# A change to a kernel

A Trainium2 kernel in Tile. Each change is traced through the code before it is run; then its result is given, and at the end why.

## The inputs

From the reference program:

~~~python
kernel_name = 'mk_gnn_preln_d1_gnn_r8_1a4c0d'
_drawn_inputs = setup_inputs
def setup_inputs(seed: int=0):
    np.random.seed(seed)
    _w = jnp.asarray
    def _rec_inputs():
        import jax
        import jax.numpy as jnp
        _gk = jax.random.key(seed)
        x = -0.0005121 + 1.001 * jax.random.normal(jax.random.fold_in(_gk, 1), (6250, 64), jnp.float32)
        _s = jax.random.randint(jax.random.fold_in(_gk, 2), (100000,), 0, 6250, jnp.int32)
        _d = jax.random.randint(jax.random.fold_in(_gk, 3), (100000,), 0, 6250, jnp.int32)
        _loop = jnp.arange(6250, dtype=jnp.int32)
        src = jnp.concatenate([_s, _d, _loop])
        dst = jnp.concatenate([_d, _s, _loop])
        _o = jnp.argsort(dst, stable=True)
        src = src[_o]
        dst = dst[_o]
        edge_attr_64 = -8.16379e-05 + 0.999858 * jax.random.normal(jax.random.fold_in(_gk, 12), (206250, 64), jnp.float32)
        return (x, src, dst, edge_attr_64)
    x, src, dst, edge_attr_64 = _rec_inputs()
    def _L0_gnn_setup():
        import jax, jax.numpy as jnp
        import numpy as np
        N_NODES = 6250
        N_EDGES = 200000
        HID = 64
        key = jax.random.key(seed)
        ks = jax.random.split(key, 8)
        node_feat = jax.random.normal(ks[0], (N_NODES, HID), dtype=jnp.float32)
        edge_feat = jax.random.normal(ks[1], (N_EDGES, HID), dtype=jnp.float32)
        src = jax.random.randint(ks[2], (N_EDGES,), 0, N_NODES, dtype=jnp.int32)
        dst = jax.random.randint(ks[3], (N_EDGES,), 0, N_NODES, dtype=jnp.int32)
        s1 = 1.0 / np.sqrt(HID)
        s2 = 1.0 / np.sqrt(2 * HID)
        W1 = jax.random.uniform(ks[4], (HID, 2 * HID), jnp.float32, -s1, s1)
        b1 = jax.random.uniform(ks[5], (2 * HID,), jnp.float32, -s1, s1)
        W2 = jax.random.uniform(ks[6], (2 * HID, HID), jnp.float32, -s2, s2)
        b2 = jax.random.uniform(ks[7], (HID,), jnp.float32, -s2, s2)
        return {'node_feat': node_feat, 'edge_feat': edge_feat, 'src': src, 'dst': dst, 'W1': W1, 'b1': b1, 'W2': W2, 'b2': b2}
    _L0_gnn_all = _L0_gnn_setup()
    _L0_gnn_in = {k: v for k, v in _L0_gnn_all.items() if k in ('W1', 'b1', 'W2', 'b2')}
    del _L0_gnn_all
    return {'x': x, 'src': src, 'dst': dst, 'edge_attr_64': edge_attr_64, 'L0_gnn_W1': _L0_gnn_in['W1'], 'L0_gnn_b1': _L0_gnn_in['b1'], 'L0_gnn_W2': _L0_gnn_in['W2'], 'L0_gnn_b2': _L0_gnn_in['b2']}
def setup_inputs(seed=0):
    import zlib
    import numpy as np
    out = dict(_drawn_inputs(seed))
    spreads = {}
    factors = {'L0_gnn_b1': 7.07, 'L0_gnn_b2': 3.761}
    for name, (base, spread) in spreads.items():
        noise = np.random.default_rng([zlib.crc32(name.encode()), seed]).standard_normal(out[name].shape)
        drawn = base * np.exp(spread * noise) if base else spread * noise
        out[name] = jnp.asarray(drawn.astype(out[name].dtype))
    for name, factor in factors.items():
        out[name] = (out[name] * factor).astype(out[name].dtype)
    return out
~~~

## The kernel

This version passes the check below. Parts that the changes do not touch are left out, as marked.

~~~python
import struct
from contextlib import ExitStack
import concourse.bass as bass
import concourse.tile as tile
from concourse import mybir
from concourse.bass import ds
from concourse.masks import make_identity
from concourse._compat import with_exitstack
F32 = mybir.dt.float32
BF16 = mybir.dt.bfloat16
I32 = mybir.dt.int32
I16 = mybir.dt.int16
# ... lines 13 to 16 left out
OP = mybir.AluOpType
AX = mybir.AxisListType
PSUM = bass.MemoryType.PSUM
P = 128
N = 6250
E = 206250
D = 64
HID = 128
EPS = 1e-5
NP = 126
J = 8
G = -(-E // (P * J))
# ... lines 29 to 39 left out
QP = 32
# ... lines 41 to 44 left out
GP = 20
GA = G - GP
EA = GA * P * J
JL = 4
assert (E - (G - 1) * P * J) <= P * JL and J % JL == 0
HI = 49
LO_BITS = 7
DST_BITS = 13
V = 3
SLOTS = 127
NX = 14
BT = 84
BN = V * BT
NW = 23
SB = 6
ST = 6
STEPS = BT // ST
FRESH = 8
# ... lines 63 to 77 stand in the diff
LAST_CHUNKS = ((4, 4), (8, 8))
HOT_AT = (3, 6, 10)
LAST_HOT_AT = (2, 5)
TAKE = 0
PLACE = 3
GROUPS = (1, 3)
LAST_GROUPS = (1, 5)
LAYERS = {11: 2}
LAST_LAYERS = {1: 2, 4: 2, 7: 2}
BY_VECTOR = 24
BTL = 56
PAIR = 2 * ST
WPC = 64
# ... lines 91 to 95 left out
FAR = 16383
# ... lines 97 to 100 left out
NT = -(-NC // RC)
L1 = 256
NR = GN * P * J // L1 // P
Q1 = 64
QA = Q1 + P
assert Q1 % 32 == 0 and Q1 + 96 <= GA < QA
DUMP = N + 2
A8 = 8
WS = 4
WL = 2
WE = 4
MARK = 0x4300
DIGIT_BITS = 0x4200
ONE = 0x3c
TOP = 0x60
HOTS = 3
ROWS = 2
EB = 36
HT = 18
R = 7 * EB
assert EB % HT == 0 and HT % ST == 0 and 32 * WS == P and 32 * WL >= HI and STEPS % 2 == 0 and FRESH % 2 == 0
# ... lines 122 to 127 left out
NEED_P = N - 31 * GP - 6
OPENING_US = 25.0
QUIET_GATHERS = 8
def four_bytes(byte):
    return struct.unpack("<f", bytes([byte] * 4))[0]
@with_exitstack
def gnn_kernel(ctx: ExitStack, tc: tile.TileContext, x, src_t, dst_t, dst_g, edge, w1, b1, w2, b2, out):
# ... lines 135 to 140 left out
    assert max(pairs) == NP and 2 * sum(pairs) == N
    def nodes(b):
        return start[b + 1] - start[b]
    def columns_of_block(b):
        return BN if b < NW - 1 else BTL * V
    def block_of(n):
        b = min(n // STEPS, NW - 1)
        return b, n - b * STEPS
    consts = ctx.enter_context(tc.tile_pool(name="consts", bufs=1))
    dram = ctx.enter_context(tc.tile_pool(name="dram", bufs=1, space=bass.MemoryType.DRAM))
    ps = ctx.enter_context(tc.tile_pool(name="ps", bufs=2, space=PSUM))
    work = ctx.enter_context(tc.tile_pool(name="work", bufs=2))
    small = ctx.enter_context(tc.tile_pool(name="small", bufs=1))
    table = dram.tile([HI * P, D], F32, name="table")
    packed = dram.tile([QA * P * J, 1], I32, name="packed")
    packed_1 = dram.tile([(Q1 + 1) * P * J, 1], I32, name="packed_1")
    agg = consts.tile([P, ACOLS], F32, name="sums")
    kq = consts.tile([P, 2, R, 2, 2], BF16, name="kq")
# ... lines 159 to 164 stand in the diff
    pr = pools[0].__enter__()
    order = tc.manual_schedule()
    order.__enter__()
# ... lines 168 to 173 stand in the diff
    nc.sync.dma_start(dstn[:Q1 + 1, 0], dst_rows[:Q1 + 1])
    firstp_i = pr.tile([1, GP + GA % 2], I32, name="firstp_i")
    nc.scalar.dma_start(firstp_i.rearrange("o (q h k) -> o q h k", h=2, k=1),
# ... lines 177 to 183 stand in the diff
        queue.dma_start(xl[:, h0:h1, :], x[h0 * P:h1 * P, :].rearrange("(h l) d -> l h d", l=P))
    nc.sync.dma_start(xl[:N % P, HI - 1, :], x[N - N % P:, :])
    load_x(0, nc.sync)
    load_x(1, nc.sync)
    zero = small.tile([P, 1], F32, name="zero")
    nc.vector.memset(zero, 0.0)
    starts = small.tile([1, NT * RC], F32, name="starts")
    nc.vector.memset(starts, 0.0)
    ones = consts.tile([P, P], F32, name="ones")
    nc.vector.memset(ones, 1.0)
    onesb = small.tile([P, P], BF16, name="onesb")
    nc.vector.memset(onesb, 1.0)
    minus = pr.tile([P, P], BF16, name="minus")
# ... lines 197 to 203 stand in the diff
                             bias=float(FAR << DST_BITS))
    parts = [(0, Q1), (Q1, GA)]
    srcf = src.bitcast(F32)
    pts = {}
    def src_turn(k):
        a, z = parts[k]
        nc.scalar.activation(srcf[:, a * J:z * J], src[:, a * J:z * J], AF.Copy)
        pts[k] = ps.tile([P, J, P], F32, tag="pc", name="psrc")
        for j in range(J):
            nc.tensor.transpose(pts[k][:z - a, j, :], srcf.rearrange("p (g j) -> p g j", j=J)[:, a:z, j], ident)
    HW = V * P
# ... lines 215 to 223 left out
    shift = consts.tile([P, 2 * P], F32, name="shift")
# ... lines 225 to 227 left out
    iota = consts.tile([P, WR], F32, name="iota")
    nc.gpsimd.iota(iota, pattern=[[1, WR]], base=0, channel_multiplier=0,
                   allow_small_or_imprecise_dtypes=True)
    iota_a = consts.tile([P, A8], BF16, name="iota_a")
    nc.gpsimd.iota(iota_a, pattern=[[4, A8]], base=P, channel_multiplier=0,
                   allow_small_or_imprecise_dtypes=True)
    iota_w = consts.tile([P, WE], BF16, name="iota_w")
# ... lines 235 to 237 left out
    for k, of in enumerate((1.0 - W, 0.5, WQ - 0.5)):
        nc.gpsimd.memset(edge_w[:, k:k + 1], of)
    needed = small.tile([1, GP], F32, name="needed")
    nc.gpsimd.iota(needed, pattern=[[31, GP]], base=NEED_P, channel_multiplier=0,
# ... lines 242 to 244 left out
    begins_i = pr.tile([P, NC], I32, name="begins_i")
# ... lines 246 to 254 left out
    select = consts.tile([P, W], F32, name="select")
    nc.gpsimd.memset(select, 1.0)
    for q in range(JQ):
        part = select[q * QP:(q + 1) * QP, :]
        nc.gpsimd.affine_select(part, part, pattern=[[1, W]], compare_op=OP.is_equal, fill=0.0, base=-QS[q],
                                channel_multiplier=-1)
        nc.gpsimd.affine_select(part, part, pattern=[[0, W]], compare_op=OP.is_ge, fill=0.0, base=WQ - 1,
# ... lines 262 to 265 left out
    squares_at, rows_at = 0, HI * D
    junk_at = rows_at + 8 * L1
    stat_at = rows_at + 11 * L1
    assert stat_at + 4 * HI + IC <= ACOLS and junk_at + L1 // 2 <= stat_at
# ... lines 270 to 272 left out
    nc.vector.tensor_tensor(from_hw, firsts.unsqueeze(2).to_broadcast([P, NR, IC + 1]),
                            iota_hw.unsqueeze(1).to_broadcast([P, NR, IC + 1]), op=OP.is_ge)
# ... lines 275 to 279 left out
    nc.vector.tensor_tensor(in_hw, from_hw[:, :, :IC], from_hw[:, :, 1:], op=OP.subtract)
    less = pr.tile([P, NR, P], BF16, tag="less", name="less")
    nc.vector.tensor_tensor(less, rest.unsqueeze(2).to_broadcast([P, NR, P]),
                            iota_v.unsqueeze(1).to_broadcast([P, NR, P]), op=OP.is_lt)
# ... lines 284 to 291 left out
    row_i = agg[:, stat_at + 4 * HI:stat_at + 4 * HI + IC].bitcast(I32)
# ... lines 293 to 302 left out
    identb = consts.tile([P, P], BF16, name="identb")
# ... lines 304 to 308 left out
    nc.gpsimd.memset(limit[:, :4], float(Q1 * P * J))
    nc.gpsimd.memset(limit[:, 4:], float(EA))
    first = small.tile([P, IC, 2], F32, name="first")
    first_i = small.tile([P, IC], I32, name="first_i")
    rows_of = {}
    def fetch_row(i):
        at = rows_at + i % 7 * L1 if i < 14 else rows_at + 7 * L1
        rows_of[i] = agg[:, at:at + L1].bitcast(I32)
        gather(rows_of[i], dst_g.rearrange("q h (r k) -> (q h r) k", k=L1), row_i[:, i:i + 1])
    def seek(i0, n):
        for i in range(i0, i0 + n):
            nc.scalar.activation(agg[:, junk_at:junk_at + L1 // 2].bitcast(BF16), rows_of[i], AF.Sign,
                                 bias=nhalf[:, i:i + 1], accum_out=first[:, i, 1:2])
# ... lines 322 to 326 left out
    rel = consts.tile([P, NT * RC, JQ, JP], BF16, name="rel")
    dst_p = consts.tile([P, GP, J], I32, name="dst_p")
    rel_p = dst_p.bitcast(F32)
    base_i = consts.tile([1, GP], I32, name="base_i")
    row2 = small.tile([P, GP], F32, name="row2")
    starts_i = small.tile([1, NC], I32, name="starts_i")
    cols = small.tile([P, NT + 1], F32, name="cols")
    cols_i = small.tile([P, NT], I32, name="cols_i")
    known = {}
    def chunk_starts(c0, c1, tag="po", bufs=1):
# ... lines 337 to 341 left out
        known["s", c0] = px
    def chunk_rows(c0, c1):
        px = known.pop(("s", c0))
        s = starts[:, c0:c1]
        nc.vector.tensor_scalar(s, px[:1, :c1 - c0], float(G * P * J - CE), None, op0=OP.min)
        nc.vector.tensor_copy(starts_i[:, c0:c1], s)
    def chunk_quarters(t0, t1):
# ... lines 349 to 351 left out
        nc.vector.tensor_tensor(quarters, starts[:, t0 * RC:t1 * RC].unsqueeze(2).to_broadcast([1, n, JQ]),
                                row_e.unsqueeze(1).to_broadcast([1, n, JQ]), op=OP.add)
        known["q", t0] = quarters
    def chunk_column(px, t, of):
        nc.tensor.matmul(px[:, t:t + 1], of.rearrange("o c q -> o (c q)"), ones[0:1, 0:1], start=True, stop=True)
    def chunk_columns(t0, t1):
        if ("t", t0) not in known:
            known["t", t0] = ps.tile([P, NT + 1], F32, tag="po", name="pcols", bufs=1)
        quarters = known.pop(("q", t0))
        for t in range(t0, t1):
            chunk_column(known["t", t0], t, quarters[:, (t - t0) * RC:(t - t0 + 1) * RC, :])
    def chunk_numbers():
        known["t", 0] = ps.tile([P, NT + 1], F32, tag="po", name="pcols", bufs=1)
        chunk_column(known["t", 0], NT, row_n)
    def chunk_index(t0, t1):
        px = known.pop(("t", t0))
# ... lines 368 to 371 left out
    pvs = {}
    dsts = {}
    def fetch_dst(t):
        dsts[t] = late.tile([P, CQ], I32, tag="dstq", bufs=2, name="dstq")
        gather(dsts[t], dst_g.rearrange("q h (k o) -> (q h k) o", o=1), cols_i[:, t:t + 1])
    def chunk_nodes(t):
        dst = dsts.pop(t)
        relq = dst.bitcast(F32)
        nc.vector.tensor_scalar(relq, dst, cols[:, NT:], float(CN * RC * t), op0=OP.subtract, op1=OP.subtract)
        nc.vector.scalar_tensor_tensor(relq, iota_q, cols[:, t:t + 1], relq, op0=OP.subtract, op1=OP.max)
        known["n", t] = relq
    def chunk_turn(t):
        relq = known.pop(("n", t)).rearrange("r (p k) -> r k p", k=JP)
        pt = ps.tile([P, JP, P], F32, tag="po", name="pdst", bufs=1)
        for k in range(JP):
            nc.tensor.transpose(pt[:, k, :], relq[:, k, :], ident)
        nc.scalar.activation(rel[:, t * RC:(t + 1) * RC].rearrange("p c q k -> p (c q) k"),
                             pt.rearrange("p k r -> p r k"), AF.Copy)
# ... lines 390 to 399 left out
    def load_chunk(u, k):
# ... lines 401 to 403 left out
        if k == 0:
            first_edges[u] = nc.values_load_multi_w_load_instructions(
                starts_i[0:1, c:c + n], engines=[mybir.EngineType.SP], min_val=0, max_val=G * P * J - CE,
                skip_runtime_bounds_check_because="sums of edges before, at most that by a min")[1]
            feats[u] = {}
        if k < n:
            feats[u][k] = work.tile([P, CT, D], F32, name="feat", bufs=FEATS)
            nc.sync.dma_start(feats[u][k].rearrange("p (q k) d -> p q (k d)", q=JQ),
                              edge[ds(first_edges[u][k], CE), :].rearrange("(q p k) d -> p q (k d)", p=P, k=JP))
    def load(u):
        for k in range(GB):
            load_chunk(u, k)
    hot_of = {}
    by_node = {}
    def chunk_hot(u):
        _, c, n, _ = units[u]
        hot_of[u] = work.tile([P, GB, CT, WQ], F32, tag="hotf", name="hotf")
        nc.vector.tensor_tensor(hot_of[u][:, :n].rearrange("p c j w -> p (c j) w"),
                                rel[:, c:c + n].rearrange("p c q k -> p (c q k)").unsqueeze(2)
                                .to_broadcast([P, n * CT, WQ]),
                                iota[:, :WQ].unsqueeze(1).to_broadcast([P, n * CT, WQ]), op=OP.is_equal)
    def chunk_sum(u, c):
        _, _, n, i = units[u]
        at = (i * GB + c) * D
        for k in range(JP):
            for q in range(JQ):
                j = q * JP + k
                nc.tensor.matmul(bank[q * QP:q * QP + WQ, at:at + D], hot_of[u][:, c, j, :], feats[u][c][:, j, :],
# ... lines 432 to 434 left out
    def take_sums(b):
        n = sum(units[u][2] for u in of_block[b]) * D
# ... lines 437 to 444 left out
    def ring_from(b):
        return min(c for _, _, c in ring_runs(b, 0, columns_of_block(b)))
    def at_columns(b, a, z):
        return [(u, v, c - ring_from(b)) for u, v, c in ring_runs(b, a, z)]
    def chunk_place(u):
        b, c, n, i = units[u]
        for k in range(n):
            o = (c + k) * CN - start[b]
            at = (i * GB + k) * D
            for a, z, to in at_columns(b, o, o + CN):
                nc.tensor.matmul(pvs[b][k * D:(k + 1) * D, to:to + z - a], by_node[b][:, at:at + D],
                                 select[:, a - o:z - o], start=False, stop=False)
    def tiles_of(g):
        return J if g < G - 1 else JL
    to_add = []
    done_at = [0] * G
    def add_sums():
        for g, pa in to_add:
            done_at[g] = max(made)
            to = agg[:, ds(bases.pop(g), W)]
# ... lines 465 to 467 left out
    def group_hot(g):
        n = tiles_of(g)
        hot_g[g] = spare["hotp"][g % GB]
        nc.vector.tensor_tensor(hot_g[g][:, :n], rel_p[:, g - GA, :n].unsqueeze(2).to_broadcast([P, n, W]),
                                iota[:, :W].unsqueeze(1).to_broadcast([P, n, W]), op=OP.is_equal)
    def sum_group(g, tiles):
        b = g % GB
        pa = bank[:, 512 - GB * W:].rearrange("p (b w) -> p b w", b=GB)[:, b, :]
        hot = hot_g.pop(g)
        n = tiles_of(g)
        for j in range(n):
            k = j % 2 * D
            nc.tensor.matmul(pa[k:k + D, :], tiles[:, j, :], hot[:, j, :], start=(j < 2), stop=(j >= n - 2))
        sum_p = spare["sum_p"][:, b, :]
        nc.scalar.activation(sum_p, pa, AF.Copy)
        to_add.append((g, sum_p))
    def read_bases(g, n):
        got = nc.values_load_multi_w_load_instructions(
            base_i[0:1, g - GA:g - GA + n], engines=[mybir.EngineType.DVE], min_val=0, max_val=N - 1,
            skip_runtime_bounds_check_because="clamped to 0 .. N - 1 where base_i is written")[1]
        bases.update({g + i: got[i] for i in range(n)})
    xh = xl
    stat = agg[:, stat_at:stat_at + 4 * HI].rearrange("p (k h) -> p k h", k=4)
    mean, var, rs, rt = (stat[:, k, :] for k in range(4))
    squares = {}
    def wide(a, h0, h1):
        return a[:, h0:h1].unsqueeze(2).to_broadcast([P, h1 - h0, D])
    def norm_mean(k):
        h0, h1 = thirds[k]
        nc.vector.tensor_reduce(mean[:, h0:h1], xh[:, h0:h1], AX.X, OP.add)
    def norm_center(k):
        h0, h1 = thirds[k]
        nc.vector.scalar_tensor_tensor(xh[:, h0:h1], wide(mean, h0, h1), -1.0 / D, xh[:, h0:h1], op0=OP.mult, op1=OP.add)
        part = agg[:, squares_at + h0 * D:squares_at + h1 * D].rearrange("p (h d) -> p h d", d=D)
        nc.scalar.activation(part, xh[:, h0:h1], AF.Square)
        squares[k] = part
    def norm_var(k):
        h0, h1 = thirds[k]
        nc.vector.tensor_reduce(var[:, h0:h1], squares.pop(k), AX.X, OP.add)
    def norm_root():
        nc.vector.tensor_scalar(var, var, 1.0 / D, EPS, op0=OP.mult, op1=OP.add)
        nc.scalar.activation(rt, var, AF.Sqrt)
    def norm_scale():
        nc.vector.reciprocal(rs, rt)
        nc.vector.tensor_tensor(rt, rs, rs, op=OP.mult)
        nc.vector.tensor_tensor(rt, rt, var, op=OP.mult)
        nc.vector.tensor_scalar(rt, rt, -0.5, 1.5, op0=OP.mult, op1=OP.add)
        nc.vector.tensor_tensor(rs, rs, rt, op=OP.mult)
    def norm_h(k):
        h0, h1 = thirds[k]
        nc.vector.scalar_tensor_tensor(xh[:, h0:h1], xh[:, h0:h1], 0.0, wide(rs, h0, h1), op0=OP.max, op1=OP.mult)
        nc.sync.dma_start(table.rearrange("(l h) d -> l h d", l=P)[:, h0:h1, :], xh[:, h0:h1])
    uppers = {}
    def split_upper(k):
        h0, h1 = thirds[k]
# ... lines 523 to 533 stand in the diff
        pool[0] += CLEAR_US
        nc.gpsimd.memset(agg[:, a:z], 0.0)
    def fetch_words(i0, n, p, index):
        words_of[i0] = late.tile([P, 2, P], I32, name="words", bufs=2)
        for i in range(n):
            gather(words_of[i0][:p, i, :], packed_1[:, :] if i0 < 4 else packed[:, :], index[i])
# ... lines 540 to 546 stand in the diff
        a, z = parts[k]
        nc.scalar.activation(srcl[:z - a, k], pts[k][:z - a].rearrange("q j p -> q p j"), AF.Copy)
    def src_merge(k):
        n = (Q1 + 1, P)[k]
        nc.vector.scalar_tensor_tensor(dstn[:n, k], dstn[:n, k], DST_BITS, srcl[:n, k].rearrange("q p j -> q (p j)"),
                                       op0=OP.logical_shift_left, op1=OP.bitwise_or)
# ... lines 553 to 562 stand in the diff
    norm_center(0)
    norm_center(1)
# ... lines 565 to 574 stand in the diff
    nc.tensor.matmul(pe, ones[0:1, :], firstp, start=True, stop=True)
    norm_mean(2)
    norm_center(2)
    norm_var(0)
    for i in range(7, 9):
        fetch_row(i)
    norm_var(1)
    seek(2, 2)
    for i in range(9, 11):
        fetch_row(i)
    src_turn(1)
    seek(4, 3)
# ... lines 587 to 609 stand in the diff
        nc.vector.scalar_tensor_tensor(index, index, float(HI), tmp, op0=OP.mult, op1=OP.add)
    def find_groups():
        nc.vector.tensor_scalar(base_i, row2[0:1, :], 0.0, float(N - 1), op0=OP.max, op1=OP.min)
        nc.vector.tensor_tensor(rel_p, dst_p, row2.unsqueeze(2).to_broadcast([P, GP, J]), op=OP.subtract)
    unpacked = {}
    def unpack(i0, n, p, base, checked, code=None):
        words = words_of.pop(i0)[:p, :n]
        to = {}
        low = words.bitcast(I16).rearrange("p i (s o) -> p i s o", o=2)[..., 0]
        node = late.tile([P, 2, P], I32, name="node")[:p, :n]
        near = late.tile([P, 2, P], I16, name="near")[:p, :n]
        other = node.bitcast(I16)
# ... lines 622 to 628 left out
        def offsets():
            nc.vector.tensor_scalar(node, words, DST_BITS, None, op0=OP.logical_shift_right)
            for i in range(n):
                nc.vector.tensor_scalar(near[:, i], node[:, i], base[:, i:i + 1], float(V),
                                        op0=OP.subtract, op1=OP.min)
# ... lines 634 to 661 left out
    def turn_values(i, p):
        code = unpacked.pop(i)
# ... lines 664 to 673 left out
    def key_copies(i, q, cols):
        pk = turned["k", i] if q == 0 else turned.pop(("k", i))
        for a, n, at in in_ring(cols):
            nc.scalar.activation(
                kq[:, q, at:at + n].rearrange("s i k o -> s (i k) o"),
                pk[:, q, a:a + n].rearrange("s i k -> s (i k)").unsqueeze(2).to_broadcast([P, 2 * n, 2]),
                AF.Copy)
    def value_powers(i, cols):
        pw = turned.pop(("v", i))
        for a, n, at in in_ring(cols):
            nc.scalar.activation(
                kv[:, at:at + n].rearrange("s i k o -> s (i k) o"),
                pw[:, a:a + n].rearrange("s i k -> s (i k)").unsqueeze(2).to_broadcast([P, 2 * n, 2]),
                AF.Copy)
    def turn(i, p, cols):
        turn_keys(i, p)
        turn_values(i, p)
        for q in range(2):
            key_copies(i, q, cols)
        value_powers(i, cols)
# ... lines 694 to 697 left out
    def columns(i):
        a, z = i * P, min(i * P + P, NWIN)
        mid = min(max(SX, a), z)
        return [(u - a, v - a, u + o) for u, v, o in ((a, mid, 0), (mid, z, NX)) if u < v]
    second_n = consts.tile([1, NX], I32, name="second_n")
# ... lines 703 to 709 left out
    def second_next():
# ... lines 711 to 714 left out
        flags["next"] = pn
    def second_flags():
        ends, pn = flags["ends"], flags.pop("next")
# ... lines 718 to 720 left out
    def second_ranks():
# ... lines 722 to 724 left out
        for i in range(IC - 1):
            nc.tensor.matmul(prk[:, i + 1:], onesb, flag[:, i:i + 1].to_broadcast([P, IC - 1 - i]),
                             start=False, stop=(i == IC - 2))
        flags["rank"] = prk
    def second_picks():
        flag, ends, prk = flags["flag"], flags["ends"], flags.pop("rank")
        fl = small.tile([P, 4, IC], F32, name="fl")
        rank, one = fl[:, 0, :], fl[:, 1, :]
        of = fl[:, 2:4, :].rearrange("p a i -> p i a")
        nc.vector.tensor_scalar(of[:, :, 0], nfirst, float(V), None, op0=OP.add)
        nc.vector.tensor_scalar(of[:, :, 1], ends[:, :IC], float(SLOTS), float(EA), op0=OP.add, op1=OP.min)
        nc.vector.tensor_scalar(one, nfirst, float(DUMP), None, op0=OP.subtract)
        nc.vector.scalar_tensor_tensor(rank, prk, 1.0, flag, op0=OP.add, op1=OP.mult)
        pick = late.tile([P, IC, NX], F32, tag="part", name="pick")
        nc.vector.tensor_tensor(pick, rank.unsqueeze(2).to_broadcast([P, IC, NX]),
                                iota[:, 1:NX + 1].unsqueeze(1).to_broadcast([P, IC, NX]), op=OP.is_equal)
        flags["pick"], flags["of"], flags["one"] = pick, of, one
    def second_words():
        pick, of, one = flags["pick"], flags["of"], flags["one"]
        pxn = ps.tile([P, 2 + NX], F32, tag="po", name="pxn", bufs=1)
        px, pn = pxn[:, :2], pxn[:, 2:]
        for i in range(IC):
            nc.tensor.matmul(px[:NX, :], pick[:, i, :], of[:, i, :], start=(i == 0), stop=(i == IC - 1))
# ... lines 748 to 750 left out
    def second_found():
        px, pn = flags.pop("found")
        second_i = small.tile([NX, 1], I32, name="second_i")
        nc.vector.tensor_copy(second_i, px[:NX, 1:2])
        nc.vector.tensor_scalar(second_b, px[:NX, 0:1], float(V), None, op0=OP.subtract)
        nc.vector.tensor_scalar(second_n, pn[:1, :], float(DUMP), float(DUMP), op0=OP.add, op1=OP.min)
        flags["i"] = second_i
    def second_fetch():
        pool[0] += WORDS_US / 2
        fetch_words(2 * PC, 1, NX, [flags.pop("i")[:, :]])
# ... lines 761 to 764 left out
    def outside(k):
        over = ps.tile([P, 512], F32, tag="po", name="over", bufs=1)[:, :GP * J]
        nc.scalar.activation(over, rel_p.rearrange("p g j -> p (g j)"), AF.Relu, scale=1.0 if k else -1.0,
                             bias=edge_w[:, 0:1] if k else 0.0, accum_out=bad[:, k:k + 1])
    def inside_rel(n):
        part, k = divmod(n, 2)
        m = NC * CT // RP
        a = rel[:, :NC].rearrange("p c q k -> p (c q k)")[:, part * m:(part + 1) * m]
        over = ps.tile([P, 512], F32, tag="po", name="over", bufs=1)[:, :m]
        nc.scalar.activation(over, a, AF.Sign, scale=-1.0 if k else 1.0, bias=edge_w[:, 1 + k:2 + k],
                             accum_out=bad[:, 2 + n:3 + n])
    def limits():
# ... lines 777 to 783 left out
        known["b"] = pb
    odd_i = small.tile([1, 1], I32, name="odd_i")
    def limits_found():
        pb = known.pop("b")
# ... lines 788 to 797 left out
    def encode(k):
        c, n = k * EB % R, min(EB, TILES - k * EB)
        at = work.tile([P, EB, 2, A8], BF16, name="at", bufs=1)
        of = work.tile([P, EB, 2, WE], BF16, name="of", bufs=1)
        for to, iota_k, m, key in ((at, iota_a, A8, kq[:, 0]), (of, iota_w, WE, kq[:, 1])):
            nc.vector.tensor_tensor(
                to[:, :n].rearrange("s i k (m o) -> s (i k) m o", o=2),
                iota_k.rearrange("s (m o) -> s m o", o=2).unsqueeze(1).to_broadcast([P, 2 * n, m // 2, 2]),
                key[:, c:c + n].rearrange("s i k o -> s (i k) o").unsqueeze(2).to_broadcast([P, 2 * n, m // 2, 2]),
                op=OP.is_equal)
        pairs_of = of[:, :n].rearrange("s i k (m o) -> s (i k) m o", o=2)
        nc.vector.tensor_tensor(pairs_of, pairs_of, kv[:, c:c + n].rearrange("s i k o -> s (i k) o").unsqueeze(2)
                                .to_broadcast([P, 2 * n, WE // 2, 2]), op=OP.mult)
        codes[k] = at, of
    def rows_of_tiles(j):
        if j * HT >= TILES:
            return
        at, of = codes[j * HT // EB]
        o, n = j * HT % EB, min(HT, TILES - j * HT)
        hot = hotb[:, j % HOTS]
        for k, c, m in ((0, 0, WS), (1, WS * A8, WL)):
            nc.vector.tensor_tensor(
                hot[:SLOTS, :n, c:c + m * A8].rearrange("s i (w a) -> s i w a", a=A8),
                at[:SLOTS, o:o + n, k].unsqueeze(2).to_broadcast([SLOTS, n, m, A8]),
                of[:SLOTS, o:o + n, k, :m].unsqueeze(3).to_broadcast([SLOTS, n, m, A8]), op=OP.mult)
        hots[j] = hot.bitcast(F8)
    def count(n):
# ... lines 825 to 827 left out
        for j in range(m):
            hot = hots[(t0 + j) // HT][:, (t0 + j) % HT]
            nc.tensor.matmul(pc[:, j * WPC:j * WPC + HI], hot[:, :P], hot[:, P:P + HI], start=True, stop=True)
        b, s = block_of(n - 1)
        own = HI - (BY_VECTOR if n == NSTEP - 1 else 0)
        of = pc.bitcast(U8).rearrange("p (m h k) -> p h m k", h=WPC, k=4)
        for u, v, c in ring_runs(b, s * SC, s * SC + m * V):
            to = ring[:, :, c:c + v - u].rearrange("p h (m k) -> p h m k", k=V)
            u, v = u // V - s * ST, v // V - s * ST
            cuts = [0, PART[3], own] if s == STEPS - 2 else [0, own]
            for h0, h1 in zip(cuts, cuts[1:]):
                nc.scalar.activation(to[:, h0:h1], of[:, h0:h1, u:v, :V], AF.Copy)
            if own < HI:
                nc.vector.tensor_copy(to[:, own:], of[:, own:HI, u:v, :V])
    def products(b, a, z):
        if a == 0:
# ... lines 844 to 850 stand in the diff
    at = [0]
    def cut(n):
        at[0] += n
        assert at[0] <= HI * D
        return after[:, at[0] - n:at[0]]
    kept = [(b, min(b + XB, NW), b // XB % 2) for b in range(0, NW, XB)] + [(NW, NB, 2)]
    xs = [cut(n * 2 * D)[:NP].rearrange("p (b k d) -> p b k d", b=n, k=2) for n in (XB, XB, NB - NW)]
    hids = [cut(2 * BN)]
    spare["sum_p"] = cut(GB * W).rearrange("p (b w) -> p b w", b=GB)
    spare["by_node"] = cut(BN // CN * D)
    tail = cut(NX * V)
# ... lines 862 to 866 left out
    def add_products(b):
        pv = pvs.pop(b)
# ... lines 869 to 878 left out
    def add_seconds(k):
        n = min(2, NX - k)
        node = nc.values_load_multi_w_load_instructions(
            second_n[0:1, k:k + n], engines=[mybir.EngineType.DVE], min_val=0, max_val=DUMP,
            skip_runtime_bounds_check_because="sums of a node's number and 0, at most DUMP by a min")[1]
# ... lines 884 to 886 left out
    def residual(g):
        b0, b1, slot = kept[g]
        assert all(b in stored for k in range(g) if kept[k][2] == slot for b in range(*kept[k][:2]))
        b = b0
        while b < b1:
            z = b + 1
            while z < b1 and pairs[z] == pairs[b]:
                z += 1
            to = xs[slot][:, b - b0:z - b0]
            if pairs[b] < NP:
# ... lines 897 to 899 left out
    def add_b2(g):
        b0, b1, slot = kept[g]
        n = 2 * (b1 - b0)
        biased.update(range(b0, b1))
        to = xs[slot][:, :b1 - b0].rearrange("p b k d -> p (b k) d")
        nc.vector.tensor_tensor(to, to, b2s.unsqueeze(1).to_broadcast([NP, n, D]), op=OP.add)
# ... lines 906 to 908 left out
    def mlp_hidden(bs, k=0):
# ... lines 910 to 912 left out
        nc.tensor.matmul(ph, w1s, agg[:, a:z], start=True, stop=True)
        outs[bs] = hids[k][:, :z - a]
        nc.scalar.activation(outs[bs], ph, AF.Relu, bias=b1s)
    def mlp_product(bs, k=0):
        hid = outs[bs]
        po = ps.tile([P, 2, 2, D], F32, tag="pc" if k else "po", name="po", bufs=2 if k else 1)
        for i, b in enumerate(bs):
            a = start[b] - start[bs[0]]
            for k in range(2):
                nc.tensor.matmul(po[:pairs[b], i, k, :], hid[:, a + k:a + 2 * pairs[b]:2], w2s, start=True, stop=True)
# ... lines 923 to 927 left out
    def rows_of_x(bs):
        assert all(b in biased for b in bs)
        slot, b0 = next((slot, b0) for b0, b1, slot in kept if b0 <= bs[0] and bs[-1] < b1)
        return xs[slot][:pairs[bs[0]], bs[0] - b0:bs[-1] + 1 - b0]
    def mlp_add(bs):
        po = outs.pop(bs)
        for of, i in alike(bs):
            y = rows_of_x(of)
            nc.vector.tensor_tensor(y, po[:pairs[of[0]], i:i + len(of)], y, op=OP.add)
    def mlp_store(bs):
        stored.update(bs)
        for of, _ in alike(bs):
            nc.sync.dma_start(out[start[of[0]]:start[of[-1] + 1], :].rearrange("(b p k) d -> p b k d", b=len(of), k=2),
                              rows_of_x(of))
    parts_of = {}
    rows_of_h = {}
    def load_h(g):
        parts_of[g] = work.tile([P, J, D], F32, name="pfeat", bufs=ROWS)
# ... lines 946 to 952 left out
    def fetch_h(g):
        if g >= G:
            return
        rows_of_h[g] = work.tile([P, J, D], F32, name="hrows", bufs=ROWS)
        for j in range(tiles_of(g)):
            queue.append((GATHER_US, lambda j=j: gather(
                rows_of_h[g][:, j, :], table[:, :], src_p[:, (g - GA) * J + j:(g - GA) * J + j + 1])))
# ... lines 960 to 962 left out
    def pool_until(us):
        while queue and pool[0] <= us and (left[0] > 0 or queue[0][0] == 0.0):
            cost, f = queue.pop(0)
# ... lines 966 to 970 left out
        left[0] = QUIET_GATHERS
        pool[0] = max(pool[0], clock((b + 1) * STEPS) + LAND_US)
    def add_rows(g):
        n = tiles_of(g)
        to = parts_of[g][:, :n]
        nc.vector.tensor_tensor(to, to, rows_of_h.pop(g)[:, :n], op=OP.add)
        fetch_h(g + ROWS)
    def features_h(g):
        read_bases(g, 1)
        sum_group(g, parts_of.pop(g))
        if g + ROWS < G:
# ... lines 982 to 995 stand in the diff
    chunk_numbers()
    pools[0].__exit__(None, None, None)
    ring = ctx.enter_context(pools[1]).tile([P, HI, (STEPS + FRESH) * SC], F32R, name="ring")
    def src_rows():
        src_hi = late.tile([P, GP * J], I32, tag="part", name="src_hi")
        table_rows(src_p, src_hi)
    def store_list():
        everything = packed.rearrange("(q k) o -> q (k o)", k=P * J)
# ... lines 1004 to 1021 stand in the diff
        89: [lambda: chunk_rows(2 * RC, NC)],
        90: [lambda: chunk_quarters(2, NT)],
        93: [lambda: chunk_columns(2, NT)],
        95: [lambda: chunk_index(2, NT)],
        100: [lambda: outside(0), lambda: outside(1)],
        (NW - 1) * STEPS + 8: [limits],
        (NW - 1) * STEPS + 9: [limits_found],
    }
    for i, n in zip(range(7, IC), SEEKS):
        before.setdefault(n, []).append(lambda i=i: seek(i, 1))
    for k, n in enumerate(CLEARS):
        before.setdefault(n, []).append(lambda k=k: clear(k, len(CLEARS)))
    for n in range(2 * RP):
        before.setdefault(106 + 14 * n, []).append(lambda n=n: inside_rel(n))
    for k in range(3):
        before.setdefault(SPLITS[k], []).append(lambda k=k: split_upper(k))
        before.setdefault(SPLITS[k] + 1, []).append(lambda k=k: split_lower(k))
# ... lines 1039 to 1051 left out
    def turn_later(n, i, p, cols):
        for k, f in TURN:
            (turns if f in "kv" else tops).setdefault(n + k, []).append(
                {"k": lambda: turn_keys(i, p), "v": lambda: turn_values(i, p), "0": lambda: key_copies(i, 0, cols),
                 "1": lambda: key_copies(i, 1, cols), "p": lambda: value_powers(i, cols)}[f])
    for i in range(1, IC):
        c0, c1 = columns(i)[0][2], columns(i)[-1][2] + columns(i)[-1][1] - columns(i)[-1][0]
        n = min((n for n in range(deadline(c0) + 1 - TURN[-1][0]) if n % STEPS in (TURNS if i > 2 else (3,) if i < 2 else (5,)) and c1 - R <= encoded(n)),
                key=lambda n: (i > 2 and TURNS.index(n % STEPS), -n))
        if i > 1 and i % 2 == 0:
            steps = [n - k for k in ((23, 22, 9, 7, 5) if i > 2 else (4, 3, 2, 1, 1))]
            before.setdefault(max(steps[0] - 16, 3), []).append(lambda i=i: i > 2 and queue.insert(
# ... lines 1064 to 1070 stand in the diff
                                       .rearrange("p (a b c s) -> p a b c s", a=3, b=2, c=2)), [n - 4, n - 3, n - 2, n - 1, n - 1])
    turn_later(n, 2 * PC, NX, [(0, NX, SX)])
    for t in range(1, NT):
        n = 78 + 14 * t
        before.setdefault(n, []).append(lambda t=t: t > 1 and queue.insert(0, (GATHER_US, lambda: fetch_dst(t))))
        n = 48 if t == 1 else 87 + 14 * t
        before.setdefault(n, []).append(lambda t=t: chunk_nodes(t))
        before.setdefault(n + 2 + (t > 1), []).append(lambda t=t: chunk_turn(t))
    def clock(n):
        return n * HEAD_US if n < STEPS else STEPS * HEAD_US + (n - STEPS) * STEP_US
    for g in range(len(kept)):
        n = 86 + 4 * g if g < 2 else 94 if kept[g][2] == 2 else max(XB * g * STEPS + 10, 102 + 2 * STEPS * g)
        before.setdefault(n, []).append(lambda g=g: residual(g))
# ... lines 1084 to 1093 left out
        if all(b in made_ready for b in bs):
# ... lines 1095 to 1101 left out
    for b in range(NW):
        n = b * STEPS
        for u, at_c, at_h in zip(of_block[b], FIRST_CHUNKS if b == 0 else CHUNKS if b < NW - 1 else LAST_CHUNKS,
                                 FIRST_HOT_AT if b == 0 else HOT_AT if b < NW - 1 else LAST_HOT_AT):
# ... lines 1106 to 1113 left out
    h_next = added = GA
# ... lines 1115 to 1124 left out
    for n in range(NSTEP):
# ... lines 1126 to 1146 left out
        of = LAYERS if b < NW - 1 else LAST_LAYERS
        if s in of and ready:
            mlp(ready.pop(0), n, of[s])
        for f in later.pop(n, []) + turns.pop(n, []):
# ... lines 1151 to 1171 left out
    early = [m for m in ready if m[0] < NW]
    late_layers = sorted((m,) for m in range(NW, NB) if m not in queued or (m,) in ready)
    rest = range(h_next, G)
    for g in rest[:GB]:
        group_hot(g)
    for g in range(added, min(h_next + ROWS, G)):
        add_rows(g)
        pool_until(1e9)
    def last_group(g):
# ... lines 1181 to 1184 left out
        if g + ROWS < G:
# ... lines 1186 to 1188 left out
    slot = {}
    def fill(n):
        z = min(done[0] + n, HI)
# ... lines 1192 to 1195 left out
        slot[m] = len(slot) % 3
# ... lines 1197 to 1212 left out
    if early:
        hidden(early[0])
# ... lines 1215 to 1217 left out
    if early:
        output(early[0])
    layers_of(early[1:])
# ... lines 1221 to 1227 left out
    fill(HI)
# ... lines 1229 to 1231 left out
    for g in range(GA, G):
        assert done_at[g] <= 31 * (g - GA) + NEED_P, (g, done_at[g], 31 * (g - GA) + NEED_P)
    order.__exit__(None, None, None)
    odd = nc.values_load(odd_i, min_val=0, max_val=4)
    with tc.If(odd > 0):
        nc.vector.memset(agg, 0.0)
        firsts_of = hotb[:, 0].rearrange("p i w -> p (i w)")[:, :G].bitcast(F32)
        bases_of = hotb[0:1, 1].rearrange("p i w -> p (i w)")[:, :G]
        top = small.tile([P, 2, 2], F32, name="top")
        dst4 = [work.tile([P, P * J // 2], I32, tag="feat", bufs=FEATS, name="dst4") for _ in range(4)]
        for k in range(4):
            nc.sync.dma_start(dst4[k], dst_g[:, k // 2, k % 2 * (P * J // 2):(k % 2 + 1) * (P * J // 2)])
        wides = [work.tile([1, G], dt, tag="hotf", name="wides") for dt in (F32, I32)]
        for which in (OP.min, OP.max):
# ... lines 1246 to 1249 left out
            nc.vector.tensor_tensor(diag2, ident.unsqueeze(2).to_broadcast([P, P, 2]),
                                    top[:, :, 0].unsqueeze(1).to_broadcast([P, P, 2]), op=OP.mult)
            pe2 = ps.tile([P, GN], F32, tag="po", name="pe2", bufs=1)
            nc.tensor.matmul(pe2, ones, diag2.rearrange("p q h -> p (q h)"), start=True, stop=True)
            if which == OP.min:
                nc.vector.tensor_copy(firsts_of, pe2[:, :G])
                nc.vector.tensor_scalar(bases_of, firsts_of[0:1, :], 0.0, float(N - 1), op0=OP.max, op1=OP.min)
        nc.vector.tensor_tensor(wides[0], pe2[0:1, :G], firsts_of[0:1, :], op=OP.subtract)
        nc.vector.tensor_scalar(wides[1], wides[0], float(WR), None, op0=OP.add)
        nc.vector.tensor_scalar(wides[1], wides[1], WR_BITS, None, op0=OP.arith_shift_right)
        with tc.For_i(0, G, 1) as g:
            feat = work.tile([P, J, D], F32, tag="pfeat", bufs=ROWS, name="feat2")
            hsrc = work.tile([P, J, D], F32, tag="hrows", bufs=ROWS, name="hsrc")
# ... lines 1263 to 1265 left out
            index = work.tile([P, J], I32, name="index", bufs=1)
            nc.sync.dma_start(index, src_t[:, ds(g * J, J)])
            index_hi = work.tile([P, J], I32, name="index_hi", bufs=1)
            table_rows(index, index_hi)
            dst_1 = work.tile([P, J], I32, name="dst_1", bufs=1)
            nc.sync.dma_start(dst_1, dst_t[:, ds(g * J, J)])
            left = work.tile([P, J], F32, name="left", bufs=1)
            nc.vector.tensor_tensor(left, dst_1, firsts_of[:, ds(g, 1)].to_broadcast([P, J]), op=OP.subtract)
# ... lines 1274 to 1278 left out
            with tc.For_i(0, more, 1) as w:
                hot = work.tile([P, J, WR], F32, tag="hrows", bufs=ROWS, name="hotr")
                nc.vector.tensor_tensor(hot, left.unsqueeze(2).to_broadcast([P, J, WR]),
                                        iota.unsqueeze(1).to_broadcast([P, J, WR]), op=OP.is_equal)
                nc.vector.tensor_scalar(left, left, float(WR), None, op0=OP.subtract)
                pr2 = ps.tile([D, WR], F32, tag="po", name="pr2", bufs=1)
# ... lines 1285 to 1288 left out
                nc.vector.tensor_tensor(agg[:D, ds(at_n, WR)], agg[:D, ds(at_n, WR)], pr2, op=OP.add)
# ... lines 1290 to 1296 left out
def kernel(x, src, dst, edge_attr_64, L0_gnn_W1, L0_gnn_b1, L0_gnn_W2, L0_gnn_b2):
# ... lines 1298 to 1301 left out
    src_t = np.full(G * P * J, N, src.dtype)
    src_t[:E] = src
    dst_g = np.full(GN * P * J, dst[-1], dst.dtype)
    dst_g[:E] = dst
    edge_p = np.zeros((G * P * J, D), edge.dtype)
    edge_p[:E] = edge
    def by_tiles(a):
        return np.ascontiguousarray(a[:G * P * J].reshape(G, P, J).transpose(1, 0, 2).reshape(P, G * J))
    arrays = {
        "x": np.ascontiguousarray(x),
        "src_t": by_tiles(src_t),
        "dst_t": by_tiles(dst_g),
        "dst_g": dst_g.reshape(P, 2, P * J),
        "edge": edge_p,
        "w1": np.ascontiguousarray(L0_gnn_W1),
        "b1": np.ascontiguousarray(L0_gnn_b1),
        "w2": np.ascontiguousarray(L0_gnn_W2),
        "b2": np.ascontiguousarray(L0_gnn_b2),
    }
    nc = bacc.Bacc("TRN2", target_bir_lowering=False, num_devices=1)
    args = [nc.dram_tensor(f"in_{k}", a.shape, mybir.dt.from_np(a.dtype), kind="ExternalInput").ap()
            for k, a in arrays.items()]
    args.append(nc.dram_tensor("out_y", (N, D), F32, kind="ExternalOutput").ap())
# ... lines 1325 to 1328 left out
~~~

## The check

Each version is built for the chip and then run in the instruction-level simulator with its race detector on. The run must end, and the outputs must be finite and agree with the reference within bounds. A version can fail by a data race, a semaphore race, a deadlock, NaN or inf, wrong values, a read of memory that it has not written, or a refusal by the build. The simulator fills memory that was never written with NaN and refuses most reads of bytes that still belong to an earlier tile. Tile gives a tile its slot at its first write; tiles of one tag take their slots in the order in which the code first writes them, while other ready work may be reordered; a deadlock over slots is found when the kernel is built. The race detector takes semaphore waits and drains, with what follows from them, as order. Queue order serves between TensorE's matmuls and transposes, except in the row-tile case below; on another engine it does not order a compute instruction's write after an earlier compute instruction's read, whatever the distance. It also counts as data races, when nothing orders them, two engines on one PSUM bank and 32-partition quadrant, reads included; two matmuls from different row tiles of one tiling mode into one bank and quadrant; and two Pool instructions in which different Q7 cores both read or both write the same 16 partitions, the cores being counted from each operand's start partition. A wait on an engine's compute instruction covers its earlier compute instructions. Most reads of SBUF or PSUM bytes last written under another tensor's name are refused, padding included.

## Change 1, to the kernel above

~~~diff
--- before.py
+++ after.py
@@ -63,15 +63,15 @@
 SC = ST * V
 TURNS = (13, 8, 3)
 TURN = ((0, "k"), (1, "0"), (2, "1"), (2, "v"), (3, "p"))
-SPLITS = (9, 14, 16)
+SPLITS = (8, 12, 15)
 SEEKS = (30, 34, 38, 44, 48, 52, 56, 59)
 CLEARS = (33, 65, 70, 75, 28)
 SECOND = (63, 64, 65, 66, 67, 68, 69, 70)
 PART = (0, 0, 12, 12, 24, 24, 36, 36, HI)
 CHUNKS = ((9, 9), (11, 11), (13, 13))
 FEATS = 6
-FIRST_CHUNKS = ((13, 13), (15, 15), (16, 16))
-FIRST_HOT_AT = (9, 11, 14)
+FIRST_CHUNKS = ((15, 15), (16, 16), (17, 17))
+FIRST_HOT_AT = (12, 13, 16)
 FIRST_ADD = 38
 FIRST_TAKE = 5
 FIRST_PLACE = 6
@@ -159,6 +159,8 @@
     kv = consts.tile([P, R, 2, 2], BF16, name="kv")
     hotb = consts.tile([P, HOTS, HT, (WS + WL) * A8], I32, name="hotb")
     late = ctx.enter_context(tc.tile_pool(name="late", bufs=1))
+    thirds = [(0, 16), (16, 32), (32, HI)]
+    h2 = {0: ctx.enter_context(tc.tile_pool(name="part", bufs=1, side="right")).tile([P, 16, 2 * D], F32R, name="h2")}
     halves = [tc.tile_pool(name=n, bufs=1, side="right", reuse_waits="tile") for n in ("packs", "parts")]
     early = halves[0].__enter__()
     pools = [tc.tile_pool(name=n, bufs=1, reuse_waits="tile") for n in ("lists", "other")]
@@ -168,6 +170,7 @@
     firsts_i = pr.tile([P, NR], I32, name="firsts_i")
     nc.sync.dma_start(firsts_i.unsqueeze(2), dst_g.rearrange("q h (r k) -> q (h r) k", k=L1)[:, :, 0:1])
     src = pr.tile([P, GA * J], I32, name="src")
+    srcl = early.tile([P, 2, P, J], I32, name="srcl")
     dstn = early.tile([P, 2, P * J], I32, name="dstn")
     dst_rows = dst_g.rearrange("q h k -> (q h) k")
     nc.scalar.dma_start(src[:, :Q1 * J], src_t[:, :Q1 * J])
@@ -177,7 +180,6 @@
                         dst_g[GA // 2:G // 2, :, 0:1].unsqueeze(0))
     xl = consts.tile([P, HI, D], F32, tag="x", name="xl")
     nc.gpsimd.memset(xl[:, HI - 1, :], 0.0)
-    thirds = [(0, 16), (16, 32), (32, HI)]
     def load_x(k, queue):
         h0, h1 = thirds[k]
         h1 = min(h1, HI - 1)
@@ -197,7 +199,6 @@
     nc.vector.memset(minus, -1.0)
     root = small.tile([P, 1], F32, name="root")
     nc.scalar.activation(root, zero, AF.Sqrt)
-    srcl = early.tile([P, 2, P, J], I32, name="srcl")
     def src_fill(k):
         part, z = ((srcl[Q1:Q1 + 32, 0], zero[Q1:Q1 + 32]), (srcl[96:, 1], zero[96:]))[k]
         nc.scalar.activation(part.rearrange("q p j -> q (p j)"), z.to_broadcast([32, P * J]), AF.Copy,
@@ -523,11 +524,11 @@
         at = squares_at + h0 * D
         upper = agg[:, at:at + (h1 - h0) * D].rearrange("p (h d) -> p h d", d=D)
         nc.vector.tensor_scalar(upper.bitcast(I32), xh[:, h0:h1].bitcast(I32), -4096, None, op0=OP.bitwise_and)
-        nc.scalar.activation(known["h2"][:, h0:h1, :D], upper, AF.Copy)
+        nc.scalar.activation(h2[k][:, :, :D], upper, AF.Copy)
         uppers[k] = upper
     def split_lower(k):
         h0, h1 = thirds[k]
-        nc.vector.tensor_tensor(known["h2"][:, h0:h1, D:], xh[:, h0:h1], uppers.pop(k), op=OP.subtract)
+        nc.vector.tensor_tensor(h2[k][:, :, D:], xh[:, h0:h1], uppers.pop(k), op=OP.subtract)
     def clear(k, n):
         c = start[SB + 1]
         a, z = c + (ACOLS - c) * k // n, c + (ACOLS - c) * (k + 1) // n
@@ -540,7 +541,7 @@
     def fetch_pair(i0):
         n = min(2, IC - i0)
         fetch_words(i0, n, P, [first_i[:, i:i + 1] for i in range(i0, i0 + n)])
-    for i in range(4):
+    for i in range(5):
         fetch_row(i)
     fixed = hotb[96:].bitcast(F32)
     def src_copy(k):
@@ -553,10 +554,27 @@
     src_copy(0)
     load_x(2, nc.scalar)
     src_fill(1)
+    for part, byte in ((fixed[:, :, :, :WS * A8], ONE), (fixed[:, :, :, WS * A8:], TOP)):
+        nc.scalar.activation(part, zero[96:].unsqueeze(2).unsqueeze(3).to_broadcast(list(part.shape)), AF.Copy, bias=four_bytes(byte))
     src_merge(0)
     nc.sync.dma_start(packed_1.rearrange("(q k) o -> q (k o)", k=P * J), dstn[:Q1 + 1, 0])
+    w1s = consts.tile([P, HID], F32, name="w1s")
+    nc.sync.dma_start(w1s[:D, :], w1)
+    nc.sync.dma_start(w1s[D:, :], w1)
+    w2s = consts.tile([HID, D], F32, name="w2s")
+    nc.sync.dma_start(w2s, w2)
+    b1s = consts.tile([HID, 1], F32, name="b1s")
+    nc.sync.dma_start(b1s, b1.rearrange("(p o) -> p o", o=1))
+    b2s = consts.tile([NP, D], F32, name="b2s")
+    nc.sync.dma_start(b2s, b2.partition_broadcast(NP))
+    src_p = consts.tile([P, GP * J], I32, name="src_p")
+    nc.sync.dma_start(src_p, src_t[:, GA * J:])
+    nc.sync.dma_start(dst_p, dst_t.rearrange("p (g j) -> p g j", j=J)[:, GA:, :])
     nc.sync.dma_start(src[:, Q1 * J:], src_t[:, Q1 * J:GA * J])
-    nc.sync.dma_start(dstn[:, 1], dst_rows[Q1:QA])
+    for e in range(J // JL):
+        part, of = slice(e * P * JL // J, (e + 1) * P * JL // J), slice((G - 1) * J + e * JL, (G - 1) * J + (e + 1) * JL)
+        nc.sync.dma_start(src_p[part, (GP - 1) * J:(GP - 1) * J + JL], src_t[:P * JL // J, of])
+        nc.sync.dma_start(dst_p[part, GP - 1, :JL], dst_t[:P * JL // J, of])
     norm_mean(0)
     norm_mean(1)
     seek(0, 2)
@@ -565,10 +583,8 @@
     place(0, 2)
     words_of = {}
     fetch_pair(0)
-    for i in range(4, 7):
+    for i in range(5, 7):
         fetch_row(i)
-    nc.gpsimd.memset(fixed[:, :, :, :WS * A8], four_bytes(ONE))
-    nc.gpsimd.memset(fixed[:, :, :, WS * A8:], four_bytes(TOP))
     firstp = pr.tile([1, GP], F32, name="firstp")
     nc.vector.tensor_copy(firstp, firstp_i[:, GA % 2:])
     pe = ps.tile([P, GP], F32, tag="po", name="pe", bufs=1)
@@ -587,23 +603,6 @@
     for i in range(11, 13):
         fetch_row(i)
     nc.scalar.activation(row2, pe, AF.Copy)
-    src_copy(1)
-    w1s = consts.tile([P, HID], F32, name="w1s")
-    nc.sync.dma_start(w1s[:D, :], w1)
-    nc.sync.dma_start(w1s[D:, :], w1)
-    w2s = consts.tile([HID, D], F32, name="w2s")
-    nc.sync.dma_start(w2s, w2)
-    b1s = consts.tile([HID, 1], F32, name="b1s")
-    nc.sync.dma_start(b1s, b1.rearrange("(p o) -> p o", o=1))
-    b2s = consts.tile([NP, D], F32, name="b2s")
-    nc.sync.dma_start(b2s, b2.partition_broadcast(NP))
-    src_p = consts.tile([P, GP * J], I32, name="src_p")
-    nc.sync.dma_start(src_p, src_t[:, GA * J:])
-    nc.sync.dma_start(dst_p, dst_t.rearrange("p (g j) -> p g j", j=J)[:, GA:, :])
-    for e in range(J // JL):
-        part, of = slice(e * P * JL // J, (e + 1) * P * JL // J), slice((G - 1) * J + e * JL, (G - 1) * J + (e + 1) * JL)
-        nc.sync.dma_start(src_p[part, (GP - 1) * J:(GP - 1) * J + JL], src_t[:P * JL // J, of])
-        nc.sync.dma_start(dst_p[part, GP - 1, :JL], dst_t[:P * JL // J, of])
     def table_rows(index, tmp):
         nc.vector.tensor_scalar(tmp, index, LO_BITS, None, op0=OP.logical_shift_right)
         nc.vector.tensor_scalar(index, index, P - 1, None, op0=OP.bitwise_and)
@@ -844,7 +843,8 @@
             pvs[b] = ps.tile([P, 512], F32, tag="pv", name="pv")[:, :columns_of_block(b)]
         c = ring_from(b)
         for h in range(a, z):
-            nc.tensor.matmul(pvs[b], known["h2"][:, h, :], ring[:, h, c:c + columns_of_block(b)], start=(h == 0), stop=(h == HI - 1))
+            k = next(k for k in range(3) if h < thirds[k][1])
+            nc.tensor.matmul(pvs[b], h2[k][:, h - thirds[k][0], :], ring[:, h, c:c + columns_of_block(b)], start=(h == 0), stop=(h == HI - 1))
     after = consts.tile([P, HI * D], F32, tag="x", name="after")
     XB = 4
     spare = {}
@@ -982,14 +982,17 @@
             load_h(g + ROWS)
     for g in range(GA, GA + 2):
         load_h(g)
+    nc.sync.dma_start(dstn[:, 1], dst_rows[Q1:QA])
     for f in unpack_pair(0):
         f()
     turn(0, P, columns(0))
+    src_copy(1)
     place(2, 5)
     norm_var(2)
     norm_root()
     chunk_starts(0, 2 * RC, "pc", 2)
     encode(0)
+    turn(1, P, columns(1))
     rows_of_tiles(0)
     chunk_rows(0, 2 * RC)
     chunk_quarters(0, 2)
@@ -1004,18 +1007,21 @@
         nc.sync.dma_start(everything[Q1:], dstn[:, 1])
         nc.sync.dma_start(everything[:Q1], dstn[:Q1, 0])
         halves[0].__exit__(None, None, None)
-        known["h2"] = ctx.enter_context(halves[1]).tile([P, HI, 2 * D], F32R, name="h2")
+        parts_h = ctx.enter_context(halves[1])
+        for k in (1, 2):
+            h2[k] = parts_h.tile([P, thirds[k][1] - thirds[k][0], 2 * D], F32R, name="h2")
     before = {
         2: [lambda: chunk_columns(0, 2), lambda: chunk_index(0, 2), lambda: fetch_dst(0), lambda: fetch_dst(1),
             lambda: fetch_pair(2), lambda: [fetch_h(g) for g in range(GA, GA + ROWS)],
             lambda: [fetch_row(i) for i in range(13, IC)]],
         3: [norm_scale],
-        4: [lambda: src_merge(1), store_list],
-        5: [lambda: norm_h(0), lambda: chunk_nodes(0), lambda: load(0)],
-        6: [lambda: chunk_turn(0), lambda: load(1)],
+        5: [lambda: norm_h(0), lambda: load(0)],
+        6: [lambda: load(1)],
         8: [lambda: load(2)],
-        11: [lambda: norm_h(1)],
-        13: [lambda: norm_h(2), src_rows],
+        10: [lambda: src_merge(1), store_list, lambda: chunk_nodes(0)],
+        11: [lambda: chunk_turn(0), lambda: norm_h(1)],
+        14: [lambda: norm_h(2)],
+        18: [src_rows],
         61: [lambda: place(7, IC - 7)],
         26: [find_groups],
         87: [lambda: chunk_starts(2 * RC, NC)],
@@ -1064,7 +1070,8 @@
                 0, (WORDS_US * 2, lambda: fetch_pair(i))))
             unpack_later(lambda i=i: unpack_pair(i), steps)
         assert n <= (NW - 1) * STEPS + 7
-        turn_later(n, i, P, columns(i))
+        if i > 1:
+            turn_later(n, i, P, columns(i))
     n = 82
     assert n + TURN[-1][0] <= deadline(SX)
     unpack_later(lambda: unpack(2 * PC, 1, NX, second_b, NX, after[:, :3 * 2 * 2 * P // 2].bitcast(I16)
~~~

### Trace

**Step 1, inventory in diff order.**
- Constants: SPLITS 9/14/16 becomes 8/12/15; FIRST_CHUNKS and FIRST_HOT_AT move later.
- `thirds` is moved up. `h2` becomes a dict, with `h2[0]` in a new right-side pool "part" of [P,16,128] F32R.
- `srcl` is created before `dstn` in pool "packs".
- The `split_upper` and `split_lower` targets become `h2[k]`, indexed from 0.
- `fetch_row(4)` is issued earlier.
- The `fixed` rows 96.. of `hotb` are filled by ScalarE activations instead of two Pool memsets.
- The loads of w1s, w2s, b1s, b2s, src_p and dst_p move earlier. The `dstn[:, 1]` load moves later, before `unpack_pair(0)`.
- `src_copy(1)` now follows `turn(0)`, and `turn(1)` moves into the opening.
- `products` picks `h2[k]` and a local h.
- `store_list` opens pool "parts" and makes `h2[1]` and `h2[2]` there in a loop. The `before` table is shifted and `turn_later` skips i = 1.

**Step 2, right-side space.** Before, packs took srcl 2·128·8·4 = 8192 B plus dstn 8192 B = 16384 B, and parts took 49·128·4 = 25088 B. Now "part" holds 16·128·4 = 8192 B throughout. With packs that makes 24576 B. If both later tiles had their own room it would be 8192 + 8192 + 17·512 = 8704, so 25088 B. The ring, 49·22·18·4 = 77616 B, stands beside the same 25088 B peak as before. The nesting part, then packs closed, then parts opened is last-in first-out. No excess of space is found.

**Step 3, indices of `products`.** h = 0 gives k = 0, local 0. h = 15 gives k = 0, local 15. h = 16 gives k = 1, local 0. h = 31 gives local 15. h = 32 gives k = 2, local 0, and h = 48 gives local 16 of 17. All lie inside their shapes, and start and stop still fall at h = 0 and h = 48.

**Step 4, order of the splits.** `norm_h(0)` is at 5 and split 0 at 8. `norm_h(1)` is at 11 and split 1 at 12. `norm_h(2)` is at 14 and split 2 at 15. `store_list` runs at 10, so `h2[1]` and `h2[2]` exist as Python objects when the lambdas of 12 and 15 run. Split 0 at 8 needs only `h2[0]`, made at the top. No KeyError arises.

**Step 5, which slot does each tile of "parts" get?** The lines are `parts_h = ctx.enter_context(halves[1])` and `h2[k] = parts_h.tile([P, thirds[k][1] - thirds[k][0], 2 * D], F32R, name="h2")` for k in (1, 2). The pool is opened with `bufs=1`, and no `tag` or `bufs` is given at the call. Do the two calls share a tag? The kernel itself shows how a missing tag is taken: `feats[u][k] = work.tile(..., name="feat", bufs=FEATS)` is assigned to a subscript, and the fallback asks for that same ring by `tag="feat", bufs=FEATS, name="dst4"`. Likewise `name="pfeat"` and `name="hrows"` are later met by `tag="pfeat"` and `tag="hrows"`. The name therefore serves as the tag. `h2[1]` and `h2[2]` share tag "h2", with one slot of max(8192, 8704) = 8704 B. `h2[0]` has the same name but lives in another pool and is untouched by this.

**Step 6, are the two lifetimes disjoint?** The first write of `h2[1]` is `nc.scalar.activation(h2[k][:, :, :D], upper, AF.Copy)` at step 12, and its slot is free once packs' tiles are released. The first write of `h2[2]` is the same line at step 15. It needs the slot back, so it waits for the release of `h2[1]`, which depends on all accessors. Those accessors include `products(b, ...)` for h = 16..31 of every block from 0 to 22: block 0, a middle block such as 11, and block 22. Within block 0 the group of `pvs[0]` also runs h = 32..48 on `h2[2]`. Those TensorE matmuls stand before block 1's reads of `h2[1]`. So `h2[2]`'s first write waits for block 22's matmuls, which stand behind block 0's matmuls that read `h2[2]`. That is a cycle, closed under any interleaving, since even the lone pair block 0 h = 32 and block 1 h = 16 makes it. ScalarE's queue would be stopped too, with the ring copies of `count` behind the blocked activation.

**Step 7, can `reuse_waits="tile"` open the cycle?** It governs how space that a closed pool leaves is waited for, which concerns srcl and dstn against parts. The old single `h2` of all 49 rows never had a second tile on its tag. Nothing printed gives either call a distinct tag or `bufs=2`.

**Step 8, the Scalar fills of `hotb`.** `zero[96:]` is [32,1]; two unsqueezes give [32,1,1,1], broadcast to [32,3,18,32] and [32,3,18,16]. That matches `part` at start partition 96 for both. Copy of 0 plus bias gives the same float words, 0x3c3c3c3c and 0x60606060, both finite. Later hot writes cover only `:SLOTS`, which overlaps rows 96..126; Tile records that write after write. Row 127 keeps the constant. Closed.

**Step 9, moved loads.** `dstn[:, 1]` is written before `src_merge(1)` at 10 reads it, and `src_p` before `src_rows` at 18. `dst_p` is loaded before `find_groups` at 26. The partial reloads of `src_p` and `dst_p` follow the whole loads, and Tile orders these overlapping DMA writes by semaphore. `store_list` stores both halves before packs closes, and its tiles' releases cover those DMAs.

**Step 10, PSUM "pc".** `psrc` is 8·128·4 = 4096 B, two banks. `pts[1]` is now held across `turn(0)`, because `src_copy(1)` comes after it. If `turn_keys` and `turn_values` both take "pc" with two slots, keys, values and psrc would make three live tiles. Their allocation lines are left out, so nothing is concluded here. `turn(1)` uses index 1 of `unpack_pair(0)`, which fetched indices 0 and 1, so its data exists.

**Step 11, weighing.** The space, the split indices, the fills and the moved loads hold. The certain fault is the shared tag "h2" in a one-slot pool: the second tile can never get its slot while the first is still needed beside it. This is met while the kernel is built, before any simulated value or race. The forecast is a slot deadlock found by the build.

Verdict before the run: it deadlocks (chance of passing: 6 in 100).

### Result

The version deadlocked.

~~~text
DeadlockException: Deadlock detected!
Tile h2_583 (needed by I-639, InstActivation from kernel.py::527) is waiting for a slot of tag 'h2' (without tag= or offset=, a tile's tag is its name) of pool 'parts' (bufs=1); all of that tag's slots are held by h2_582.
Tile feat_781 (needed by I-782, InstDMACopy from kernel.py::412) is waiting for a slot of tag 'feat' (without tag= or offset=, a tile's tag is its name) of pool 'work' (bufs=6); all of that tag's slots are held by feat_547, feat_549, feat_686, feat_700, feat_720, feat_734.
If the tiles on a line above must be live at the same time, raise bufs= for their tag or give some of them another tag.
  line 1332, in kernel: with tile.TileContext(nc) as tc:
~~~

## Trying a fix

Steps 5 and 6 found this fault: h2_582 is `h2[1]`, holding the one slot of tag 'h2' in pool 'parts', and h2_583 is `h2[2]`, first written by the split activation at line 527. The feat_781 line reads as its consequence. Each tile needs its own tag.

~~~diff
--- before.py
+++ after.py
@@ -1010,5 +1010,5 @@
         parts_h = ctx.enter_context(halves[1])
         for k in (1, 2):
-            h2[k] = parts_h.tile([P, thirds[k][1] - thirds[k][0], 2 * D], F32R, name="h2")
+            h2[k] = parts_h.tile([P, thirds[k][1] - thirds[k][0], 2 * D], F32R, tag=f"h2_{k}", name="h2")
     before = {
         2: [lambda: chunk_columns(0, 2), lambda: chunk_index(0, 2), lambda: fetch_dst(0), lambda: fetch_dst(1),
~~~

With tags h2_1 and h2_2 each tile owns a slot, so the second split no longer waits for the products. Pool 'parts' grows to 8192 + 8704 = 16896 B, 25088 B with 'part', the earlier peak. The feat wait should vanish with its cause. Risks: `psrc` held across `turn(0)` in tag 'pc', the moved loads, and the later `src_merge(1)` and `store_list`, which the deadlock may have hidden. Chance of passing: 72 in 100.

The patched version passed the check.

The run confirms that separate tags cure the fault: with that one line changed, both deadlock lines are gone and the check passes, though the patched version was not run on a chip. The patch adds no order and gives up nothing of the change. Pool 'parts' grows from 8704 to 16896 B, which beside 'part' makes 25088 B again, the earlier figure. No second printed place shows the same slip.

## Why change 1 failed

The rule that decides the case is in the message: without `tag=` or `offset=`, a tile's tag is its name. Two tiles made in a loop under one name in a pool opened with `bufs=1` therefore take turns on a single slot, although `products` reads both again in every block: block 1 still has to read `h2[1]` after block 0 has read `h2[2]`.

Before the change there was one `h2` tile of 49 rows, so nothing else claimed the tag. `h2[0]` may keep the name because it lies in a pool of its own.

On a chip. The build stops while the instructions are being ordered, so no program exists and nothing reaches a chip.

The trace in hindsight. The forecast was right, and for the true cause. Steps 5 and 6 decided it and hold: the name serves as the tag, and one slot would have to serve two tiles, of which later blocks still need the first when block 0 needs the second. Step 10 left the 'pc' slots open because the allocation lines of `turn_keys` and `turn_values` are left out; the patched version keeps that order, and no failure arises there in the check. Step 10 has a slip that decides nothing: `fetch_pair(0)` fetches indices 0 and 1, not `unpack_pair(0)`.

To carry over. When one tile is split into several, check that those of one pool that must live at once have their own names, tags or offsets, or enough `bufs` slots, since a tile without `tag=` or `offset=` takes its name as tag.
